# Start-up of the first unit: key masking moved to another engine and the second row-maximum step moved earlier in the schedule

A Trainium2 kernel in raw Bass, reviewed for correctness before it was run.

## The reference

~~~python
import numpy as np
import jax
import jax.numpy as jnp
def _softmax(x, axis=-1):
    return jax.nn.softmax(x, axis=axis)
def _gelu(x):
    return jax.nn.gelu(x, approximate=True)
def _silu(x):
    return jax.nn.silu(x)
def _sigmoid(x):
    return jax.nn.sigmoid(x)
def _layernorm(x, axis=-1, eps=1e-05):
    m = jnp.mean(x, axis=axis, keepdims=True)
    v = jnp.var(x, axis=axis, keepdims=True)
    return (x - m) / jnp.sqrt(v + eps)
def _scatter_add(tgt, idx, src, axis=0):
    return tgt.at[idx].add(src)
def _segment_sum(src, seg, n):
    return jax.ops.segment_sum(src, seg, n)
kernel_name = 'mk_metaformer_d1_conv_nhwc128_r4_08de2f'
def setup_inputs(seed: int=0):
    np.random.seed(seed)
    _w = jnp.asarray
    def _rec_inputs():
        import jax
        import jax.numpy as jnp
        _gk = jax.random.key(seed)
        x = -0.0002091 + 1 * jax.random.normal(jax.random.fold_in(_gk, 1), (16, 56, 56, 32), jnp.float32)
        return x
    x = _rec_inputs()
    def _L0_conv_setup():
        import jax, jax.numpy as jnp
        import numpy as np
        WS, SHIFT, HEADS = (7, 3, 4)
        def _rel_index(ws):
            coords = np.stack(np.meshgrid(np.arange(ws), np.arange(ws), indexing='ij')).reshape(2, -1)
            rel = (coords[:, :, None] - coords[:, None, :]).transpose(1, 2, 0)
            rel[:, :, 0] += ws - 1
            rel[:, :, 1] += ws - 1
            rel[:, :, 0] *= 2 * ws - 1
            return rel.sum(-1)
        def _attn_mask(H, W, ws, shift):
            img = np.zeros((H, W))
            cnt = 0
            sl = (slice(0, -ws), slice(-ws, -shift), slice(-shift, None))
            for h in sl:
                for w in sl:
                    img[h, w] = cnt
                    cnt += 1
            mw = img.reshape(H // ws, ws, W // ws, ws).transpose(0, 2, 1, 3).reshape(-1, ws * ws)
            diff = mw[:, None, :] - mw[:, :, None]
            return np.where(diff != 0, -100.0, 0.0).astype(np.float32)
        key = jax.random.key(seed)
        ks = jax.random.split(key, 5)
        B, H, W, C = (16, 56, 56, 32)
        x = jax.random.normal(ks[0], (B, H, W, C), dtype=jnp.float32)
        w_qkv = jax.random.normal(ks[1], (C, 3 * C), dtype=jnp.float32) * 0.02
        b_qkv = jnp.zeros((3 * C,), dtype=jnp.float32)
        w_proj = jax.random.normal(ks[2], (C, C), dtype=jnp.float32) * 0.02
        b_proj = jnp.zeros((C,), dtype=jnp.float32)
        rel_table = jax.random.normal(ks[3], ((2 * WS - 1) ** 2, HEADS), dtype=jnp.float32) * 0.02
        return {'x': x, 'w_qkv': w_qkv, 'b_qkv': b_qkv, 'w_proj': w_proj, 'b_proj': b_proj, 'rel_table': rel_table}
    _L0_conv_all = _L0_conv_setup()
    _L0_conv_in = {k: v for k, v in _L0_conv_all.items() if k in ('w_qkv', 'b_qkv', 'w_proj', 'b_proj', 'rel_table')}
    del _L0_conv_all
    def _L0_ffn_setup():
        import jax, jax.numpy as jnp
        import numpy as np
        B, N, D, C, E, K = (8, 2048, 32, 32, 8, 2)
        key = jax.random.key(seed)
        k0, k1, k2 = jax.random.split(key, 3)
        x = jax.random.normal(k0, (B, N, D), dtype=jnp.float32)
        router_w = jax.random.normal(k1, (D, E), dtype=jnp.float32) * 0.05
        router_b = jnp.zeros((E,), dtype=jnp.float32)
        expert_w = jax.random.normal(k2, (E, D, C), dtype=jnp.float32) * (1.0 / np.sqrt(D))
        expert_b = jnp.zeros((E, C), dtype=jnp.float32)
        return {'x': x, 'router_w': router_w, 'router_b': router_b, 'expert_w': expert_w, 'expert_b': expert_b}
    _L0_ffn_all = _L0_ffn_setup()
    _L0_ffn_in = {k: v for k, v in _L0_ffn_all.items() if k in ('router_w', 'router_b', 'expert_w', 'expert_b')}
    del _L0_ffn_all
    return {'x': x, 'L0_conv_w_qkv': _L0_conv_in['w_qkv'], 'L0_conv_b_qkv': _L0_conv_in['b_qkv'], 'L0_conv_w_proj': _L0_conv_in['w_proj'], 'L0_conv_b_proj': _L0_conv_in['b_proj'], 'L0_conv_rel_table': _L0_conv_in['rel_table'], 'L0_ffn_router_w': _L0_ffn_in['router_w'], 'L0_ffn_router_b': _L0_ffn_in['router_b'], 'L0_ffn_expert_w': _L0_ffn_in['expert_w'], 'L0_ffn_expert_b': _L0_ffn_in['expert_b']}
def reference(x, L0_conv_w_qkv, L0_conv_b_qkv, L0_conv_w_proj, L0_conv_b_proj, L0_conv_rel_table, L0_ffn_router_w, L0_ffn_router_b, L0_ffn_expert_w, L0_ffn_expert_b):
    import jax
    import jax.numpy as jnp
    def _L0_conv_ref(x, w_qkv, b_qkv, w_proj, b_proj, rel_table):
        import jax, jax.numpy as jnp
        import numpy as np
        WS, SHIFT, HEADS = (7, 3, 4)
        def _rel_index(ws):
            coords = np.stack(np.meshgrid(np.arange(ws), np.arange(ws), indexing='ij')).reshape(2, -1)
            rel = (coords[:, :, None] - coords[:, None, :]).transpose(1, 2, 0)
            rel[:, :, 0] += ws - 1
            rel[:, :, 1] += ws - 1
            rel[:, :, 0] *= 2 * ws - 1
            return rel.sum(-1)
        def _attn_mask(H, W, ws, shift):
            img = np.zeros((H, W))
            cnt = 0
            sl = (slice(0, -ws), slice(-ws, -shift), slice(-shift, None))
            for h in sl:
                for w in sl:
                    img[h, w] = cnt
                    cnt += 1
            mw = img.reshape(H // ws, ws, W // ws, ws).transpose(0, 2, 1, 3).reshape(-1, ws * ws)
            diff = mw[:, None, :] - mw[:, :, None]
            return np.where(diff != 0, -100.0, 0.0).astype(np.float32)
        B, H, W, C = x.shape
        ws, shift, nh = (WS, SHIFT, HEADS)
        d = C // nh
        scale = d ** (-0.5)
        N = ws * ws
        mask = jnp.asarray(_attn_mask(H, W, ws, shift))
        rel_idx = _rel_index(ws).reshape(-1)
        xs = jnp.roll(x, (-shift, -shift), axis=(1, 2))
        xw = xs.reshape(B, H // ws, ws, W // ws, ws, C).transpose(0, 1, 3, 2, 4, 5).reshape(-1, N, C)
        Bn = xw.shape[0]
        qkv = (xw @ w_qkv + b_qkv).reshape(Bn, N, 3, nh, d).transpose(2, 0, 3, 1, 4)
        q, k, v = (qkv[0] * scale, qkv[1], qkv[2])
        attn = jax.nn.softmax(jnp.einsum('bhnd,bhmd->bhnm', q, k), axis=-1)
        bias = rel_table[rel_idx].reshape(N, N, nh).transpose(2, 0, 1)
        attn = attn + bias[None]
        nW = mask.shape[0]
        attn = (attn.reshape(Bn // nW, nW, nh, N, N) + mask[None, :, None]).reshape(Bn, nh, N, N)
        out = jnp.einsum('bhnm,bhmd->bhnd', attn, v).transpose(0, 2, 1, 3).reshape(Bn, N, C)
        out = out @ w_proj + b_proj
        out = out.reshape(B, H // ws, W // ws, ws, ws, C).transpose(0, 1, 3, 2, 4, 5).reshape(B, H, W, C)
        return jnp.roll(out, (shift, shift), axis=(1, 2))
    def _L0_ffn_ref(x, router_w, router_b, expert_w, expert_b):
        import jax, jax.numpy as jnp
        import numpy as np
        B, N, D, C, E, K = (8, 2048, 32, 32, 8, 2)
        router_probs = jax.nn.softmax(x @ router_w + router_b, axis=-1)
        top_p, top_i = jax.lax.top_k(router_probs, K)
        top_p = top_p / jnp.sum(top_p, axis=-1, keepdims=True)
        expert_out = jnp.einsum('bnd,edc->bnec', x, expert_w) + expert_b
        gathered = jnp.take_along_axis(expert_out, top_i[..., None], axis=2)
        return jnp.einsum('bnk,bnkc->bnc', top_p, gathered)
    def _gn(v, G=32, eps=1e-05):
        B_, H_, W_, C_ = v.shape
        g = v.reshape(B_, H_, W_, G, C_ // G)
        m = jnp.mean(g, axis=(1, 2, 4), keepdims=True)
        s = jnp.var(g, axis=(1, 2, 4), keepdims=True)
        return ((g - m) / jnp.sqrt(s + eps)).reshape(v.shape)
    def _ln_c(v, eps=1e-06):
        m = jnp.mean(v, axis=-1, keepdims=True)
        s = jnp.var(v, axis=-1, keepdims=True)
        return (v - m) / jnp.sqrt(s + eps)
    def _ln_t(v, eps=1e-05):
        m = jnp.mean(v, axis=-1, keepdims=True)
        s = jnp.var(v, axis=-1, keepdims=True)
        return (v - m) / jnp.sqrt(s + eps)
    def _to_tokens(v):
        B_, H_, W_, C_ = v.shape
        return v.reshape(B_, H_ * W_, C_)
    def _from_tokens(t, like):
        return t.reshape(like.shape)
    x = x + _L0_conv_ref(_ln_c(x), L0_conv_w_qkv, L0_conv_b_qkv, L0_conv_w_proj, L0_conv_b_proj, L0_conv_rel_table)
    t = _to_tokens(x)
    t = t + _L0_ffn_ref(_ln_t(t), L0_ffn_router_w, L0_ffn_router_b, L0_ffn_expert_w, L0_ffn_expert_b)
    x = _from_tokens(t, x)
    return x
_drawn_inputs = setup_inputs
def setup_inputs(seed=0):
    import zlib
    import numpy as np
    out = dict(_drawn_inputs(seed))
    spreads = {'L0_conv_b_qkv': (0.0, 0.1),
     'L0_conv_b_proj': (0.0, 0.716),
     'L0_ffn_router_b': (0.0, 0.44),
     'L0_ffn_expert_b': (0.0, 0.8)}
    factors = {'L0_conv_rel_table': 200.0}
    for name, (base, spread) in spreads.items():
        noise = np.random.default_rng([zlib.crc32(name.encode()), seed]).standard_normal(out[name].shape)
        drawn = base * np.exp(spread * noise) if base else spread * noise
        out[name] = jnp.asarray(drawn.astype(out[name].dtype))
    for name, factor in factors.items():
        out[name] = (out[name] * factor).astype(out[name].dtype)
    return out
~~~

## The kernel before

This version passed the check below.

Parts that the change does not touch are left out, as marked.

~~~python
from contextlib import ExitStack
import numpy as np
import concourse.bass as bass
from concourse import mybir
F32 = mybir.dt.float32
F32R = mybir.dt.float32r
BF16 = mybir.dt.bfloat16
ALU = mybir.AluOpType
ACT = mybir.ActivationFunctionType
AX = mybir.AxisListType.X
IMAGES, SIDE, C = 16, 56, 32
WS, SHIFT, HEADS = 7, 3, 4
D = C // HEADS
SCALE = float(D) ** -0.5
N = WS * WS
E = 8
UNITS = 16
ROWS = 2 * SIDE
A = 4
Q = 16
TOK = A * WS
COLS = Q * N
HALF = COLS // 2
PAD = 64
SLOT = 18
HN = HEADS * N
GROUPS = Q // 4
PAIRS = Q // 2
LN1_EPS, LN2_EPS = 1e-6, 1e-5
BELOW_ALL = -3.0e38
ROW_CUTS = ((0, 48), (48, 53), (53, 56))
COL_CUTS = ((0, 25), (25, 28))
TRANSFERS = 2 * len(ROW_CUTS) * len(COL_CUTS)
PRE_FILLS = 10
TOKEN_FILLS = 5
WEIGHT_FILLS = 19
MIX_PRODUCTS = (5, 9, 13, 16)
TOP2_STEPS = 22
PROBS_STEP = 15
GAP_STEP = 9
NORM1 = ("load", "norm1_center", "norm1_square", "norm1_scale")
PRE_ORDER = ("keep", "xt", "qk", "place", "kmask", "v", "ob")
LATE = ("wt", "mix", "mix_drain", "final", "store")
SIDE_TASKS = {
    (0, 0): [("ot", 1), ("keep", 0), ("wt", 0), ("load", 0), ("y", 0), ("mix", 0), ("back", 0), ("mix", 1), ("y", 1), ("back", 1), ("norm2_center", 0), ("xt", 0), ("mix", 2)],
    (0, 1): [("xt", 1), ("mix", 3)],
    (0, 2): [],
    (0, 3): [("norm2_square", 0), ("qk", 0), ("mix", 4)],
    (1, 0): [("mix", 5), ("norm2_scale", 0), ("norm1_center", 0), ("qk", 1), ("mix", 6), ("kmask", 0)],
    (1, 1): [("mix", 7), ("qk", 2)],
    (1, 2): [],
    (1, 3): [("mix", 8)],
    (2, 0): [("mix", 9), ("mix_drain", 0), ("mix", 10), ("place", 0), ("x2t", 0), ("mix", 11)],
    (2, 1): [],
    (2, 2): [("norm1_square", 0), ("qk", 3), ("x2t", 1), ("mix", 12)],
    (2, 3): [("norm1_scale", 0), ("router", 0), ("top2", 0), ("kmask", 1)],
    (3, 0): [("mix", 13), ("top2", 1), ("mix", 14), ("replicate", 0), ("top2", 2), ("v", 0), ("mix", 15), ("top2_exp", 0)],
    (3, 1): [("v", 1), ("top2", 3), ("place", 1), ("mix", 16)],
    (3, 2): [("top2", 4), ("mix_drain", 1), ("ob", 0), ("final", 0), ("top2", 5)],
    (3, 3): [("ot", 0), ("final", 1), ("top2", 6), ("store", 0), ("top2", 7), ("ob", 1)],
}
PRE_NAMES = (("xt", 0), ("xt", 1), ("qk", 0), ("qk", 1), ("qk", 2), ("qk", 3), ("v", 0), ("v", 1), ("ob", 0), ("ob", 1))
TOKEN_NAMES = (("y", 0), ("y", 1), ("x2t", 0), ("x2t", 1), ("router", 0))
SHARED_BANK = {"xt": ("pre", 0), "qk": ("pre", 2), "v": ("pre", 6), "ob": ("pre", 8), "ot": ("ot", 0),
               "y": ("token", 0), "x2t": ("token", 2), "router": ("token", 4)}
SUM_STARTS = {5: 0, 13: 1}
ON_ACC = {("ot", 1), ("xt", 1), ("qk", 0), ("y", 1), ("ot", 0), ("ob", 0), ("router", 0), ("x2t", 1)}
def bank_order():
    for place in sorted(SIDE_TASKS):
        for name, i in SIDE_TASKS[place]:
            if name in SHARED_BANK:
                yield name, i
            elif name == "mix" and i in SUM_STARTS:
                yield "sum", SUM_STARTS[i]
BANK_ORDER = list(bank_order())
def on_acc(name, i):
    return name == "sum" or (name, i) in ON_ACC
PROLOGUE = (
    (0, "load"), (0, "norm1_center"), (0, "keep"), (0, "norm1_square"), (1, "load"), (0, "norm1_scale"), (0, "xt"),
    (0, "xt"), (0, "prepare"), (1, "norm1_center"), (1, "keep"), (1, "norm1_square"), (0, "qk"), (0, "qk"),
    (0, "kmask"), (1, "norm1_scale"), (0, "place"), (0, "qk"), (0, "qk"), (0, "maximum"), (0, "v"), (0, "v"),
    (0, "shift"), (0, "place"))
AFTER_FIRST_SCORES = (("ob", 0), ("ob", 1), ("kmask", 1))
TAIL = ((1, 4), (0, 1), (1, 2), (0, 2), (1, 1), (0, 3), (1, 1), (0, 11), (1, 2), (0, 1), (1, 2), (0, 1), (1, 2),
        (0, 2), (1, 3), (0, 2), (2, 1), (1, 1), (2, 4), (1, 1), (2, 12), (1, 1), (2, 4), (1, 1), (2, 3))
def later(name, i):
    return -2 if name == "sum" else 1 if name in PRE_ORDER else 0 if (name, i) == ("ot", 0) else -1
class Unit:
    def __init__(self, n, slab, par, number=None):
        self.n, self.slab, self.par = n, slab, par
        self.number = number
    def has_before(self, back):
        return self.number is None or self.number >= back
    def has_after(self):
        return self.number is None or self.number < UNITS - 1
    def after(self):
        return Unit(self.n + 1, None, None)
    def before(self, back):
        return Unit(self.n - back, None, None)
    def moved(self, by):
        if self.number is None:
            return Unit(self.n + by, None, None)
        return fixed(self.n + by) if 0 <= self.n + by < UNITS else None
def fixed(n):
    return Unit(n, n // 2, n % 2, n)
def macro_step(older, post, att, ahead, next_unit):
    def side(place):
        for name, i in SIDE_TASKS.get(place, ()):
            unit = (next_unit if name in NORM1 else ahead if name in PRE_ORDER else
                    older if name in LATE else att if (name, i) == ("ot", 0) else post)
            if unit is not None:
                yield name, unit, i
    for g in range(GROUPS):
        yield "scores", att, g
        yield from side((g, 0))
        unit, k = (att, g + 1) if g + 1 < GROUPS else (ahead, 0)
        if unit is not None:
            yield "maximum", unit, k
        yield from side((g, 1))
        yield "pv", att, g
        yield from side((g, 2))
        if unit is not None:
            yield "shift", unit, k
        yield from side((g, 3))
def program(eng):
    unit = [fixed(n) for n in range(UNITS)] + [None, None]
    seen = []
    for n, name in PROLOGUE:
        k = seen.count((n, name))
        seen.append((n, name))
        yield name, unit[n], k
    for name, u, i in macro_step(None, None, *unit[0:3]):
        if name != "keep":
            yield name, u, i
        if name == "scores" and i == 0:
            yield from ((name, u, i) for name, i in AFTER_FIRST_SCORES)
    yield from macro_step(None, *unit[0:4])
    yield from macro_step(*unit[0:5])
    yield from macro_step(*unit[1:6])
    for n in range(2, UNITS - 2):
        yield from macro_step(*unit[n:n + 5])
    tasks = [task for place in sorted(SIDE_TASKS) for task in SIDE_TASKS[place]]
    late = [task for task in tasks if task[0] in LATE]
    rest = [task for task in tasks if task[0] not in NORM1 + PRE_ORDER + LATE and task != ("ot", 0)]
    chains = [[(name, unit[UNITS - 2], i) for name, i in late], [(name, unit[UNITS - 1], i) for name, i in rest],
              [(name, unit[UNITS - 1], i) for name, i in late]]
    for chain, count in TAIL:
        for _ in range(count):
            if chains[chain]:
                yield chains[chain].pop(0)
    for chain in chains:
        yield from chain
def shape_constants():
    jj, ii = np.arange(N) // WS, np.arange(N) % WS
    late = lambda t: (t >= WS - SHIFT).astype(int)
    mask = np.zeros((128, 4, PAD), np.float32)
    for kind in range(4):
        for g in range(2):
            region = late(ii) * (kind & g) + 2 * late(jj) * (kind >> 1)
            mask[PAD * g:PAD * g + N, kind, :N] = np.where(region[:, None] != region[None, :], -100.0, 0.0)
    shift_sel = np.zeros((128, 2, N), np.float32)
    for a in range(A):
        for piece in range(2):
            for x in range(2):
                shift_sel[32 * a + 16 * x + piece, x] = 1.0
    partition = np.arange(128)
    head_rows = (partition[:, None] // D % HEADS == np.arange(HEADS)).astype(np.float32)
    weight_sel = np.zeros((96, 2, A, 4, C), np.float32)
    for part in range(3):
# ... lines 170 to 174 left out
    rank = np.tile(np.arange(E, 0, -1, dtype=np.float32), (128, 1))
    return {
        "ident": np.eye(128, dtype=np.float32), "mask": mask, "rank": rank,
        "identb": np.eye(128, dtype=np.float32), "first3": first3, "shift_sel": shift_sel,
        "weight_sel": weight_sel, "head_rows": head_rows,
    }
CONST_COLS = {"ident": 128, "mask": 4 * PAD, "rank": E, "head_rows": HEADS}
CONST_BF16_COLS = {"identb": 128, "first3": 128, "shift_sel": 2 * N, "weight_sel": E * 128}
WEIGHT_COLS = {"wq": 128, "wk": 128, "biases": 3, "wv": 128, "w_proj": 128,
# ... lines 184 to 192 left out
def laid_out_weights(w_qkv, b_qkv, w_proj, b_proj, router_w, router_b, expert_w, expert_b):
    zeros = lambda *shape: np.zeros(shape, np.float32)
    wq, wk = zeros(A, C, A, C), zeros(A, C, A, C)
    wv = zeros(A, C, A, C)
    w_proj_rows = zeros(A, HEADS, D, A, C)
    wr = zeros(A, C, A, E)
    we = expert_w.reshape(2, 4, C, C).transpose(1, 2, 0, 3)
    biases = zeros(A, C, 3)
    eb_raw = zeros(3, A, E, A, C)
    for a in range(A):
# ... lines 203 to 207 left out
        biases[a, :, 0], biases[a, :, 1] = b_qkv[0:C], b_qkv[C:2 * C]
        for h in range(HEADS):
            w_proj_rows[a, h, :, a, :] = w_proj[D * h:D * h + D]
    rows = lambda t, n: np.ascontiguousarray(t).reshape(n, -1)
# ... lines 212 to 218 left out
def metaformer_block(nc, x, weights, rel_table, consts, consts_bf16, out):
    with ExitStack() as ctx:
        def sb(name, shape, dt=F32):
            return ctx.enter_context(nc.sbuf_tensor(name, shape, dt))
        def bank(name):
            return ctx.enter_context(nc.psum_tensor(name, [128, 512], F32))
# ... lines 225 to 236 left out
        shift_sel = part["shift_sel"].rearrange("p (x m) -> p x m", x=2)
        head_rows = part["head_rows"]
        weight_sel = part["weight_sel"][0:96, :].rearrange("p (s a m) -> p s a m", s=2, a=A)
        wq, wk = part["wq"], part["wk"]
# ... lines 241 to 290 left out
        ps_win = ctx.enter_context(nc.psum_tensor("ps_win", [128, A, 512], F32))
# ... lines 292 to 309 left out
        def sem(name):
            return ctx.enter_context(nc.semaphore(name))
# ... lines 312 to 410 left out
        def _(sp):
# ... lines 412 to 417 left out
            def replicate(w, _):
                sp.wait_ge(token_drained, upto("token_drained", w, 3))
                if w.has_before(2):
                    sp.wait_ge(mixed, upto("mixed", w.before(2)))
                x4p = x4[w.par]
                for a in range(A):
                    sp.dma_start(x4p[0:C, a, :], x2t[C * a:C * a + C, :]).then_inc(x4_first, 16)
# ... lines 425 to 444 left out
            sp.wait_ge(out_stored, UNITS * per_unit["out_stored"])
        @block.gpsimd
        def _(pool):
            def norm1_center(v, _):
                pool.wait_ge(sum1, upto("sum1", v))
                nc.gpsimd.tensor_tensor(st1[:, 1, :], st1[:, 0, :], minus_1_c[:, :], ALU.mult).then_inc(mean1, 1)
                pool.wait_ge(mean1, upto("mean1", v))
                if v.has_before(1):
                    pool.wait_ge(pre_filled, upto("pre_filled", v.before(1), 1))
                nc.gpsimd.tensor_tensor(
                    xc1[:, :, :, :], xin.rearrange("p j k c -> p k j c"),
                    st1[:, 1, :].rearrange("p (j k) -> p k j", j=A).unsqueeze(3).to_broadcast([ROWS, WS, A, C]),
                    ALU.add).then_inc(centered1, 1)
            def norm1_scale(v, _):
                if v.number:
                    pool.wait_ge(sqsum1, upto("sqsum1", v))
                    nc.gpsimd.tensor_tensor(st1[:, 3, :], st1[:, 2, :], plus_1_c[:, :], ALU.mult).then_inc(meansq1, 1)
                    pool.wait_ge(meansq1, upto("meansq1", v))
                    nc.gpsimd.tensor_tensor(st1[:, 3, :], st1[:, 3, :], eps1[:, :], ALU.add).then_inc(var1, 1)
                pool.wait_ge(var1, upto("var1", v))
                nc.gpsimd.tensor_tensor(st1[:, 4, :], st1[:, 3, :], minus_half[:, :], ALU.pow).then_inc(rstd1, 1)
                pool.wait_ge(rstd1, upto("rstd1", v))
                pool.wait_ge(squared1, upto("squared1", v))
                xc = xc1[:, :, :, :].rearrange("p k j c -> p (k j) c")
                nc.gpsimd.tensor_tensor(xc, xc, over(st1[:, 4, :], C), ALU.mult).then_inc(normed1, 1)
            def keep(v, _):
                pool.wait_ge(x_loaded, upto("x_loaded", v))
                if v.number == 2:
                    pool.wait_ge(weights_loaded, 32)
                if v.has_before(2):
                    pool.wait_ge(token_drained, upto("token_drained", v.before(2), 1))
                nc.gpsimd.tensor_tensor(
                    x_kept[v.par].rearrange("p j k c -> p (j k) c"), xin.rearrange("p j k c -> p (j k) c"),
                    proj_bias.unsqueeze(1).to_broadcast([ROWS, TOK, C]), ALU.add).then_inc(x_kept_ready, 1)
            def norm2_center(w, _):
                pool.wait_ge(sum2, upto("sum2", w))
                nc.gpsimd.tensor_tensor(st2[:, 1, :], st2[:, 0, :], minus_1_c[:, :], ALU.mult).then_inc(mean2, 1)
                pool.wait_ge(mean2, upto("mean2", w))
                if w.has_before(1):
                    pool.wait_ge(token_filled, upto("token_filled", w.before(1), 3))
                nc.gpsimd.tensor_tensor(
                    xc2[:, :, :, :], x2[w.par].rearrange("p j k c -> p k j c"),
                    st2[:, 1, :].rearrange("p (j k) -> p k j", j=A).unsqueeze(3).to_broadcast([ROWS, WS, A, C]),
                    ALU.add).then_inc(centered2, 1)
            def norm2_scale(w, _):
                pool.wait_ge(sqsum2, upto("sqsum2", w))
                nc.gpsimd.tensor_tensor(st2[:, 3, :], st2[:, 2, :], plus_1_c[:, :], ALU.mult).then_inc(meansq2, 1)
                pool.wait_ge(meansq2, upto("meansq2", w))
                nc.gpsimd.tensor_tensor(st2[:, 3, :], st2[:, 3, :], eps2[:, :], ALU.add).then_inc(var2, 1)
                pool.wait_ge(var2, upto("var2", w))
                nc.gpsimd.tensor_tensor(st2[:, 4, :], st2[:, 3, :], minus_half[:, :], ALU.pow).then_inc(rstd2, 1)
                pool.wait_ge(rstd2, upto("rstd2", w))
                pool.wait_ge(squared2, upto("squared2", w))
                xc = xc2[:, :, :, :].rearrange("p k j c -> p (k j) c")
                nc.gpsimd.tensor_tensor(xc, xc, over(st2[:, 4, :], C), ALU.mult).then_inc(normed2, 1)
            def place(v, i):
                pool.wait_ge(pre_drained, upto("pre_drained", v, 2 + 2 * i))
                if v.has_before(1):
                    pool.wait_ge(scores_filled, upto("scores_filled", v.before(1), 2 * i + 1))
                nc.gpsimd.tensor_tensor(turn[:, 2 * v.par + i:2 * v.par + i + 1], minus_half[0:1, 0:1], minus_half[0:1, 0:1], ALU.add)
                for h in range(HEADS):
                    nc.gpsimd.tensor_scalar(qbd[i][:, :, h, :], qp[v.par][:, 8 * i:8 * i + 8, :], head_rows[:, h:h + 1], 1.0,
                                            ALU.mult, ALU.mult).then_inc(q_placed, 1)
            def pv(u, g):
                pool.wait_ge(pv_drained, upto("pv_drained", u, g))
                pool.wait_ge(pre_drained, upto("pre_drained", u))
                o = on[:, g, :, :].rearrange("p k r -> p (k r)")
                nc.gpsimd.tensor_tensor(o, o, obs[u.par][:, g, :, :, :, :].rearrange("p k a h d -> p (k a h d)"),
                                        ALU.add).then_inc(o_ready, 1)
            at = [0]
            def link(ins, w):
                ins.then_inc(top2_step, 1)
                pool.wait_ge(top2_step, upto("top2_step", w, at[0]))
                at[0] += 1
            def top2(w, i):
                tt = nc.gpsimd.tensor_tensor
                if i == 5:
                    at[0] = PROBS_STEP
                    pool.wait_ge(top2_step, upto("top2_step", w, PROBS_STEP - 1))
                    link(tt(pick1[:, :, :], pick1[:, :, :], over(top[:, 5, :], E), ALU.mult), w)
                    link(tt(pick2[:, :, :], pick2[:, :, :], over(top[:, 4, :], E), ALU.mult), w)
                    link(tt(mixw[:, :, :], pick1[:, :, :], pick2[:, :, :], ALU.add), w)
                    return
                parts = [w_parts[:, :, k, :] for k in range(3)]
                view = lambda t: t[:, :, :].rearrange("p (k j) e -> p k (j e)", j=A)
                whole, rest = view(mixw), view(mix_rest)
                if i == 6:
                    if w.has_before(1):
                        pool.wait_ge(weight_filled, upto("weight_filled", w.before(1), 0))
                    link(tt(parts[0], view(pick1), view(pick2), ALU.add), w)
                    link(tt(rest, whole, parts[0], ALU.subtract), w)
                else:
                    link(tt(parts[1], whole, parts[0], ALU.subtract), w)
                    link(tt(parts[2], rest, parts[1], ALU.subtract), w)
                    assert at[0] == TOP2_STEPS, at[0]
            for tile, value in ((minus_half, -0.5), (minus_1_c, -1.0 / C), (plus_1_c, 1.0 / C), (eps1, LN1_EPS),
                                (eps2, LN2_EPS)):
                nc.gpsimd.memset(tile[:, :], value)
            for i in range(2):
                nc.gpsimd.memset(ms[i][:, :, :], 0.0).then_inc(zeroed_pool, 1)
            pool.wait_ge(zeroed_pool, 2)
            for step, unit, i in program(pool):
                if step == "norm1_center" and unit.number > 0:
                    norm1_center(unit, i)
                elif step == "keep" and unit.number > 1:
                    keep(unit, i)
                elif step == "norm1_scale":
                    norm1_scale(unit, i)
                elif step == "norm2_center":
                    norm2_center(unit, i)
                elif step == "norm2_scale":
                    norm2_scale(unit, i)
                elif step == "pv":
                    pv(unit, i)
                elif step == "place" and unit.number > 0:
                    if unit.number == 1 and i == 0:
                        pool.wait_ge(consts_loaded, 16)
                    place(unit, i)
                elif step == "top2" and i >= 5:
                    top2(unit, i)
        @block.scalar
        def _(act):
            def norm1_square(v, _):
                if v.has_before(3):
                    act.wait_ge(sqsum2, upto("sqsum2", v.before(3)))
                else:
                    if v.has_before(1):
                        act.wait_ge(sqsum1, upto("sqsum1", v.before(1)))
                act.wait_ge(centered1, upto("centered1", v))
                nc.scalar.activation(sq[:, :, :, :], xc1[:, :, :, :], ACT.Square).then_inc(squared1, 1)
            def norm2_square(w, _):
                if w.number is None or w.number + 2 < UNITS:
                    act.wait_ge(sqsum1, upto("sqsum1", Unit(w.n + 2, None, None)))
                else:
                    act.wait_ge(sqsum2, upto("sqsum2", w.before(1)))
                act.wait_ge(centered2, upto("centered2", w))
                nc.scalar.activation(sq[:, :, :, :], xc2[:, :, :, :], ACT.Square).then_inc(squared2, 1)
            def xt_drain(v, i):
                act.wait_ge(pre_filled, upto("pre_filled", v, i))
                k0, k1 = (0, 4) if i == 0 else (4, 7)
# ... lines 585 to 587 left out
                nc.scalar.copy(xt[:, :, k0:k1, :].rearrange("p q k i -> p k q i"),
                                    pre_bank(v, i)[:, 0:(k1 - k0) * ROWS].rearrange("p (k q i) -> p k q i", q=Q, i=WS)).then_inc(pre_drained, 1)
            def qk_drain(v, i):
                act.wait_ge(pre_filled, upto("pre_filled", v, 2 + i))
# ... lines 592 to 595 left out
                if i % 2 == 0:
                    nc.scalar.activation(qp[v.par][:, half, :], src, ACT.Identity, bias=biases[:, 2:3],
                                         scale=SCALE).then_inc(pre_drained, 1)
                    return
                if v.has_before(2):
                    act.wait_ge(scores_filled, upto("scores_filled", v.before(2)))
                nc.scalar.activation(kp[v.par][:, half, :], src, ACT.Identity, bias=biases[:, 1:2]).then_inc(pre_drained, 1)
            def kmask(v, i):
                act.wait_ge(pre_drained, upto("pre_drained", v, 3 + 2 * i))
                if v.has_before(1):
                    act.wait_ge(max_filled, upto("max_filled", v.before(1), 2 * i + 1))
                for h in range(HEADS):
                    ins = nc.scalar.activation(kbd[i][:, :, h, :], kp[v.par][:, 8 * i:8 * i + 8, :], ACT.Copy,
                                               scale=head_rows[:, h:h + 1])
                ins.then_inc(k_masked, 1)
            def v_drain(v, i):
                act.wait_ge(pre_filled, upto("pre_filled", v, 6 + i))
# ... lines 613 to 616 left out
                for g in range(2):
                    r = slice(PAD * g, PAD * g + N)
                    ins = nc.scalar.copy(
                        vb[v.par][r, 4 * i:4 * i + 4, :, :, D * g:D * g + D].rearrange("p q s h d -> p (q s h) d"),
                        pre_bank(v, 6 + i)[r, :].rearrange("p (t d) -> p t d", d=D))
                ins.then_inc(pre_drained, 1)
            def ob_drain(v, i):
                act.wait_ge(pre_filled, upto("pre_filled", v, 8 + i))
                if v.has_before(2):
                    act.wait_ge(o_ready, upto("o_ready", v.before(2)))
                for k in range(2):
                    ins = nc.scalar.copy(
                        obs[v.par][:, :, k, :, 2 * i:2 * i + 2, :],
                        pre_bank(v, 8 + i)[:, :].rearrange("p (g a h k d) -> p g a h k d", g=GROUPS, a=A, h=2, k=2)[:, :, :, :, k, :])
                ins.then_inc(pre_drained, 1)
            def ot_drain(u, i):
                act.wait_ge(ot_filled, upto("ot_filled", u, i))
# ... lines 634 to 666 left out
                act.wait_ge(weight_filled, upto("weight_filled", w, 0))
                nc.scalar.copy(wt[:, :], ps_weight[0:96, 0:COLS // 2].bitcast(BF16)).then_inc(weight_drained, 1)
            def mix_drain(w, half):
                act.wait_ge(mixed, upto("mixed", w, 2 * half + 1))
                if half == 0:
                    if w.has_before(1):
                        act.wait_ge(weight_filled, upto("weight_filled", w.before(1)))
                nc.scalar.copy(ym[:, :, :].rearrange("p k r -> p (k r)")[:, HALF * half:HALF * half + HALF],
                                    ps_acc[:, 0:HALF]).then_inc(sum_drained, 1)
            def store(w, _):
                act.wait_ge(weight_drained, upto("weight_drained", w))
                for tile, dram in list(pieces(out, xo, w))[1::2]:
                    act.dma_start(dram, tile).then_inc(out_stored, 16)
            act.dma_start(const_tile[:, :], consts).then_inc(consts_loaded, 16)
            act.dma_start(weight_tile[:, :], weights).then_inc(weights_loaded, 16)
            act.dma_start(const_bf16_tile[:, :], consts_bf16).then_inc(weights_loaded, 16)
            for step, unit, i in program(act):
                if step == "norm1_square":
                    norm1_square(unit, i)
                elif step == "norm2_square":
                    norm2_square(unit, i)
                elif step == "prepare" and unit.number == 0:
                    act.wait_ge(weights_ready, 1)
                elif step == "xt":
                    xt_drain(unit, i)
                elif step == "qk":
                    qk_drain(unit, i)
                elif step == "kmask":
                    kmask(unit, i)
                elif step == "v":
                    v_drain(unit, i)
                elif step == "ob":
                    ob_drain(unit, i)
                elif step == "ot":
                    ot_drain(unit, i)
                elif step == "shift":
                    shift_drain(unit, i)
                elif step == "scores":
                    exponentials(unit, i)
                elif step == "x2t":
                    x2t_drain(unit, i)
                elif step == "top2_exp":
                    top2_exp(unit, i)
                elif step == "wt":
                    wt_drain(unit, i)
                elif step == "mix_drain":
                    mix_drain(unit, i)
                elif step == "store" and unit.number == UNITS - 1:
                    store(unit, i)
        @block.vector
        def _(dve):
            def norm1_center(v, _):
                dve.wait_ge(x_loaded, upto("x_loaded", v))
                if v.has_before(1):
                    dve.wait_ge(centered1, upto("centered1", v.before(1)))
                nc.vector.tensor_reduce(st1[:, 0, :], xin.rearrange("p j k c -> p (j k) c"), AX, ALU.add).then_inc(sum1, 1)
                if v.number == 0:
                    dve.wait_ge(sum1, upto("sum1", v))
                    nc.vector.tensor_scalar(st1[:, 1, :], st1[:, 0, :], -1.0 / C, None, ALU.mult).then_inc(mean1, 1)
                    dve.wait_ge(mean1, upto("mean1", v))
                    nc.vector.tensor_tensor(
                        xc1[:, :, :, :], xin.rearrange("p j k c -> p k j c"),
                        st1[:, 1, :].rearrange("p (j k) -> p k j", j=A).unsqueeze(3).to_broadcast([ROWS, WS, A, C]),
                        ALU.add).then_inc(centered1, 1)
            def keep(v, _):
                dve.wait_ge(x_loaded, upto("x_loaded", v))
                dve.wait_ge(weights_loaded, 32)
                nc.vector.tensor_tensor(
                    x_kept[v.par].rearrange("p j k c -> p (j k) c"), xin.rearrange("p j k c -> p (j k) c"),
                    proj_bias.unsqueeze(1).to_broadcast([ROWS, TOK, C]), ALU.add).then_inc(x_kept_ready, 1)
            def place(v, i):
                dve.wait_ge(pre_drained, upto("pre_drained", v, 2 + 2 * i))
                for h in range(HEADS):
                    nc.vector.tensor_scalar(qbd[i][:, :, h, :], qp[v.par][:, 8 * i:8 * i + 8, :], head_rows[:, h:h + 1],
                                            1.0, ALU.mult, ALU.mult).then_inc(q_placed, 1)
            def norm1_scale(v, _):
                dve.wait_ge(squared1, upto("squared1", v))
# ... lines 744 to 746 left out
                if v.number == 0:
                    dve.wait_ge(sqsum1, upto("sqsum1", v))
                    nc.vector.tensor_scalar(st1[:, 3, :], st1[:, 2, :], 1.0 / C, None, ALU.mult).then_inc(meansq1, 1)
                    dve.wait_ge(meansq1, upto("meansq1", v))
                    nc.vector.tensor_scalar(st1[:, 3, :], st1[:, 3, :], LN1_EPS, None, ALU.add).then_inc(var1, 1)
            def norm2_center(w, _):
                dve.wait_ge(token_drained, upto("token_drained", w, 1))
                if w.has_before(1):
                    dve.wait_ge(centered2, upto("centered2", w.before(1)))
                nc.vector.tensor_reduce(st2[:, 0, :], x2[w.par].rearrange("p j k c -> p (j k) c"), AX, ALU.add).then_inc(sum2, 1)
            def norm2_scale(w, _):
                dve.wait_ge(squared2, upto("squared2", w))
                if w.has_before(1):
                    dve.wait_ge(normed2, upto("normed2", w.before(1)))
                nc.vector.tensor_reduce(st2[:, 2, :], sq[:, :, :, :].rearrange("p k j c -> p (k j) c"), AX, ALU.add).then_inc(sqsum2, 1)
            def maximum(u, g):
                dve.wait_ge(max_filled, upto("max_filled", u, g))
                nc.vector.tensor_reduce(
# ... lines 765 to 768 left out
                dve.wait_ge(max_taken, upto("max_taken", u, g))
                if u.number == 0 and g < 2:
                    dve.wait_ge(zeroed_pool, 2)
                if g >= 2:
                    dve.wait_ge(shift_turned, upto("shift_turned", u, g - 2))
                else:
                    if u.has_before(1):
                        dve.wait_ge(shift_turned, upto("shift_turned", u.before(1), g + 2))
                nc.vector.tensor_scalar(hi, m, -1.0, None, ALU.mult).then_inc(shift_rounded, 1)
                dve.wait_ge(shift_rounded, upto("shift_rounded", u, g))
                nc.vector.scalar_tensor_tensor(out=lo, in0=m, scalar=-1.0, in1=hi, op0=ALU.mult,
                                                    op1=ALU.subtract).then_inc(shift_split, 1)
            def pv(u, g):
# ... lines 782 to 787 left out
                nc.vector.tensor_tensor(
                    on[:, g, :, :].rearrange("p a (r d) -> p r a d", d=D),
                    sums[:, :, 0:2 * D].rearrange("p r (a d) -> p r a d", a=2),
                    rz[g % 2][:, :, :].unsqueeze(3).to_broadcast([128, 16, 2, D]), ALU.mult).then_inc(pv_drained, 1)
            def residual(w, i):
                dve.wait_ge(token_filled, upto("token_filled", w, i))
# ... lines 794 to 799 left out
                nc.vector.tensor_tensor(
                    x2[w.par][:, :, k0:k1, :].rearrange("p j k c -> p k j c"),
                    token_bank(w, i)[0:ROWS, 0:(k1 - k0) * 128].rearrange("p (k j c) -> p k j c", j=A, c=C),
                    x_kept[w.par][:, :, k0:k1, :].rearrange("p j k c -> p k j c"), ALU.add).then_inc(token_drained, 1)
            def router(w, _):
                dve.wait_ge(token_filled, upto("token_filled", w, 4))
# ... lines 806 to 847 left out
            def mix(w, i):
# ... lines 849 to 860 left out
                nc.vector.tensor_tensor(tokens if eh else zt[:, a, :], weight_bank(w, 1 + i)[:, 0:HALF], tokens,
                                        ALU.mult).then_inc(weight_drained, 1)
            def final(w, i):
                dve.wait_ge(weight_filled, upto("weight_filled", w, 17 + i))
# ... lines 865 to 871 left out
            V = nc.vector
# ... lines 873 to 882 left out
            def prepare():
                dve.wait_ge(weights_loaded, 32)
                dve.wait_ge(consts_loaded, 16)
                chain(V.tensor_scalar(biases[:, 2:3], biases[:, 0:1], SCALE, None, ALU.mult))
                chain(V.tensor_copy(eb[:, 0, :], eb_raw))
# ... lines 888 to 951 left out
        def _(pe):
# ... lines 953 to 956 left out
            def bank_free(name, u, i):
                at = BANK_ORDER.index((name, i))
                for back in range(1, 2 * len(BANK_ORDER)):
# ... lines 960 to 971 left out
                    if kind == "pre" and w.number == 0:
                        pe.wait_ge(pre_drained, upto("pre_drained", w))
                    else:
                        pe.wait_ge(drained, upto(f"{kind}_drained", w, first + j))
# ... lines 976 to 988 left out
            def pre_free(v, i, fill):
                if v.number == 0:
                    if fill >= 2:
                        pe.wait_ge(pre_drained, upto("pre_drained", v, fill - 2))
                else:
                    name = "xt" if fill < 2 else "qk" if fill < 6 else "v" if fill < 8 else "ob"
# ... lines 995 to 1002 left out
            def qk(v, i):
                pre_free(v, i, 2 + i)
                pe.wait_ge(pre_drained, upto("pre_drained", v, 1))
                b = i // 2
                mm(pre_bank(v, 2 + i)[:, 0:HALF], (wk if i % 2 else wq)[:, :],
                        xt[:, 8 * b:8 * b + 8, :, :].rearrange("p q k i -> p (q k i)"), start=True, stop=True).then_inc(pre_filled, 1)
            def v_products(v, i):
# ... lines 1010 to 1018 left out
                ins.then_inc(pre_filled, 1)
            def ob(v, i):
                pre_free(v, i, 8 + i)
                pe.wait_ge(pre_drained, upto("pre_drained", v, 7))
                bank = pre_bank(v, 8 + i)[:, :].rearrange("p (g a h d) -> p g a h d", g=GROUPS, a=A, h=2)
                values = vb[v.par].rearrange("p (g x) a h d -> p x g a h d", x=2)
# ... lines 1025 to 1033 left out
            def max_scores(u, g):
# ... lines 1035 to 1038 left out
                if g % 2 == 0:
                    pe.wait_ge(pre_drained, upto("pre_drained", u, 2 + g))
                    pe.wait_ge(k_masked, upto("k_masked", u, g // 2))
                for x in range(2):
                    for a in range(A):
# ... lines 1044 to 1055 left out
            def scores(u, g):
                pe.wait_ge(shift_rows_ready, upto("shift_rows_ready", u, g))
                if g % 2 == 0:
                    pe.wait_ge(q_placed, upto("q_placed", u, HEADS * (g // 2) + HEADS - 1))
                    pe.wait_ge(pre_drained, upto("pre_drained", u, 3 + g))
                for x in range(2):
                    for a in range(A):
# ... lines 1063 to 1166 left out
            def final(w, i):
                pe.wait_ge(sum_drained, upto("sum_drained", w))
                pe.wait_ge(weight_drained, upto("weight_drained", w, weight_free(w, 17 + i)))
                turn_back(weight_bank(w, 17 + i), i).then_inc(weight_filled, 1)
            pe.wait_ge(consts_loaded, 16)
            for step, unit, i in program(pe):
                if step == "xt":
# ... lines 1174 to 1204 left out
def kernel(x, L0_conv_w_qkv, L0_conv_b_qkv, L0_conv_w_proj, L0_conv_b_proj, L0_conv_rel_table,
# ... lines 1206 to 1220 left out
    args = [nc.dram_tensor(name, a.shape, mybir.dt.from_np(a.dtype), kind="ExternalInput").ap()
            for name, a in arrays.items()]
    args.append(nc.dram_tensor("out", (IMAGES, SIDE, SIDE, C), F32, kind="ExternalOutput").ap())
# ... lines 1224 to 1226 left out
~~~

## The change

The change shortens the start-up of the pipeline. Unit 0's second masked-key block is built on GpSimd at the end of the prologue, so ScalarE does not spend four activations on it right after its first exponentials. The second maximum of unit 0 then moves up to directly follow the first scores and the `ob` steps, and its usual place in the first macro step is skipped. Every other unit keeps its masking on ScalarE and its existing order.

~~~diff
--- before.py
+++ after.py
@@ -78,10 +78,10 @@
 PROLOGUE = (
     (0, "load"), (0, "norm1_center"), (0, "keep"), (0, "norm1_square"), (1, "load"), (0, "norm1_scale"), (0, "xt"),
     (0, "xt"), (0, "prepare"), (1, "norm1_center"), (1, "keep"), (1, "norm1_square"), (0, "qk"), (0, "qk"),
     (0, "kmask"), (1, "norm1_scale"), (0, "place"), (0, "qk"), (0, "qk"), (0, "maximum"), (0, "v"), (0, "v"),
-    (0, "shift"), (0, "place"))
-AFTER_FIRST_SCORES = (("ob", 0), ("ob", 1), ("kmask", 1))
+    (0, "shift"), (0, "place"), (0, "kmask"))
+AFTER_FIRST_SCORES = (("ob", 0), ("ob", 1), ("maximum", 1))
 TAIL = ((1, 4), (0, 1), (1, 2), (0, 2), (1, 1), (0, 3), (1, 1), (0, 11), (1, 2), (0, 1), (1, 2), (0, 1), (1, 2),
         (0, 2), (1, 3), (0, 2), (2, 1), (1, 1), (2, 4), (1, 1), (2, 12), (1, 1), (2, 4), (1, 1), (2, 3))
 def later(name, i):
     return -2 if name == "sum" else 1 if name in PRE_ORDER else 0 if (name, i) == ("ot", 0) else -1
@@ -129,12 +129,12 @@
         k = seen.count((n, name))
         seen.append((n, name))
         yield name, unit[n], k
     for name, u, i in macro_step(None, None, *unit[0:3]):
-        if name != "keep":
+        if name != "keep" and (name, u.number, i) != ("maximum", 0, 1):
             yield name, u, i
         if name == "scores" and i == 0:
-            yield from ((name, u, i) for name, i in AFTER_FIRST_SCORES)
+            yield from ((late, u, k) for late, k in AFTER_FIRST_SCORES)
     yield from macro_step(None, *unit[0:4])
     yield from macro_step(*unit[0:5])
     yield from macro_step(*unit[1:6])
     for n in range(2, UNITS - 2):
@@ -504,8 +504,14 @@
                 nc.gpsimd.tensor_tensor(turn[:, 2 * v.par + i:2 * v.par + i + 1], minus_half[0:1, 0:1], minus_half[0:1, 0:1], ALU.add)
                 for h in range(HEADS):
                     nc.gpsimd.tensor_scalar(qbd[i][:, :, h, :], qp[v.par][:, 8 * i:8 * i + 8, :], head_rows[:, h:h + 1], 1.0,
                                             ALU.mult, ALU.mult).then_inc(q_placed, 1)
+            def kmask(v, i):
+                pool.wait_ge(pre_drained, upto("pre_drained", v, 3 + 2 * i))
+                for h in range(HEADS):
+                    ins = nc.gpsimd.tensor_scalar(kbd[i][:, :, h, :], kp[v.par][:, 8 * i:8 * i + 8, :],
+                                                  head_rows[:, h:h + 1], 1.0, ALU.mult, ALU.mult)
+                ins.then_inc(k_masked, 1)
             def pv(u, g):
                 pool.wait_ge(pv_drained, upto("pv_drained", u, g))
                 pool.wait_ge(pre_drained, upto("pre_drained", u))
                 o = on[:, g, :, :].rearrange("p k r -> p (k r)")
@@ -553,8 +559,11 @@
                 elif step == "norm2_center":
                     norm2_center(unit, i)
                 elif step == "norm2_scale":
                     norm2_scale(unit, i)
+                elif step == "kmask" and unit.number == 0 and i == 1:
+                    pool.wait_ge(consts_loaded, 16)
+                    kmask(unit, i)
                 elif step == "pv":
                     pv(unit, i)
                 elif step == "place" and unit.number > 0:
                     if unit.number == 1 and i == 0:
@@ -690,9 +699,9 @@
                 elif step == "xt":
                     xt_drain(unit, i)
                 elif step == "qk":
                     qk_drain(unit, i)
-                elif step == "kmask":
+                elif step == "kmask" and not (unit.number == 0 and i == 1):
                     kmask(unit, i)
                 elif step == "v":
                     v_drain(unit, i)
                 elif step == "ob":
~~~

## The check

The check is the build for the chip, then a run in the instruction-level simulator with its race detector on. The run must end, and the outputs must be finite and agree with the reference within bounds. The ways it can end:

A. it passes
B. a data race: two accesses to the same memory (SBUF, PSUM or DRAM) that nothing orders, a PSUM bank conflict among them
C. a semaphore race: a wait that different increments can meet, or an increment or clear that is not ordered with a wait and can change what the wait sees
D. deadlock or hang: instructions wait on each other for ever, whether the build finds the cycle, the simulator stops, or the run times out
E. NaN or inf turns up in an output or on the way
F. wrong values: finite, but they differ from the reference by more than the check allows
G. a read of memory that was never written or still holds another tile's data, or an access out of bounds
H. the build refuses the kernel: no space, an operand or instruction that the hardware rules do not allow, or a check of the builder such as low-precision accumulation
I. the chip stops the program with an error

## The review, before the run

**Schedule.** The second `(0, "kmask")` in `PROLOGUE` gets `i = 1` from `seen.count`, so `kmask(0,1)` appears once and no longer in `AFTER_FIRST_SCORES`. `maximum(0,1)` is yielded after the first scores, and the filter `!= ("maximum", 0, 1)` drops its old place. The generator's `late, k` are local to it and `u` is unit 0 there. Counts stay at two `k_masked` increments per unit. ScalarE skips exactly the step GpSimd takes.

**Deadlock.** PE now runs max(0,1) before xt(1,0). Group 1 has no `k_masked` wait of its own, and its order against scores(0,0) is unchanged. GpSimd reaches `kmask(0,1)` after `norm1_scale(1)` and waits for `pre_drained` at 6, which is unit 0's fourth qk drain. PE and ScalarE reach that drain without later GpSimd work. No cycle found.

**Operands and numerics.** The new `tensor_scalar` has the form that `place` already uses on GpSimd. Its output and input views are those of ScalarE's `kmask`. Multiplying by a 0/1 column and by 1.0 gives the same values. `head_rows` is covered by `pool.wait_ge(consts_loaded, 16)`. PSUM is not touched.

**Completion.** Only the last of the four GpSimd writes increments. The Trainium skill's GPSIMD Engine Reference says completion needs all eight cores, and each core works through its queue in order. The constant memsets before `zeroed_pool` already depend on the same property.

**Data in `kbd[1]` and `kp[0]`.** `kp[0]`'s second half is ready at `pre_drained` 6. ScalarE's `kmask(1,1)` overwrites `kbd[1]` only after `max_filled` of (0,3). ScalarE rewrites `kp[0]` for unit 2 only after all of unit 0's `scores_filled`. Both are safe provided that PE's wait before max(0,2) really proves GpSimd's write.

**`k_masked`, the place that deserves the least trust.** It used to have one producer, ScalarE, so its count followed one program order. Now the intended sequence is:
- ScalarE `kmask(0,0)`: 1
- GpSimd `kmask(0,1)`: 2
- ScalarE `kmask(1,0)`: 3

The first pair is ordered. GpSimd's `pre_drained` 6 comes from a ScalarE drain issued after `kmask(0,0)`.

The second pair is the problem. PE's wait before max(0,2) is `pe.wait_ge(k_masked, upto("k_masked", u, g // 2))`, value 2. In the first macro step `("kmask", 0)` of unit 1 stands in slot (1,0), ahead of `maximum(0,2)`. That ScalarE step waits for only two things:
- its own `pre_drained` for `qk(1,1)`;
- `max_filled` of (0,1), since `2 * i + 1` is 1.

PE's max(0,1) needs `k_masked` only at 1. Its xt(1,·) needs `normed1(1)`, which GpSimd signals before `kmask(0,1)`.

The first GpSimd signals after `kmask(0,1)` are `o_ready` of (0,0) and unit 2's `mean1` and `centered1`. In the code shown ScalarE waits on none of these before `kmask(1,0)`: `norm1_square(2)` is in slot (2,2), `ob_drain` waits on `o_ready` only with `has_before(2)`, and ot(0) is in slot (3,3). DVE's `zeroed_pool` wait is older still.

So the two increments are unordered, and value 2 can be formed by 1 + GpSimd or by both ScalarE increments. In the second case PE would read `kbd[1]` with nothing proving the GpSimd writes. Likely timing favours GpSimd by a wide margin, but no wait enforces it.

Another semaphore with mixed producers, `q_placed`, does have such a chain. For `q_placed`, DVE's `place(0,1)` precedes its `maximum(0,1)`, which leads to scores(0,1), whose `scores_filled` GpSimd awaits before `place(1,0)`. For `k_masked` a separate semaphore, or a ScalarE wait on the GpSimd block before `kmask(1,0)`, would close the gap.

An omitted wait could still order the pair, or the detector could accept the order it observes. Those are the main routes to a pass.

A 0.29, B 0.08, C 0.54, D 0.03, E 0.01, F 0.01, G 0.01, H 0.02, I 0.01
Forecast: C

## The result

The version failed with a semaphore race.

~~~text
SemaphoreRace: Activation (I-1867) increments semaphore 124:k_masked from 2 to 3 and is not ordered after PE (I-6000)'s wait for it >= 2, which can be met by Pool (I-684) (incremented it to 2) and also by this update: on hardware the wait may pass after either.
~~~

## The repair

A later version passed the same check. Against the failing version:

~~~diff
--- before.py
+++ after.py
@@ -493,18 +493,20 @@
                 nc.gpsimd.tensor_tensor(st2[:, 3, :], st2[:, 3, :], eps2[:, :], ALU.add).then_inc(var2, 1)
                 pool.wait_ge(var2, upto("var2", w))
                 nc.gpsimd.tensor_tensor(st2[:, 4, :], st2[:, 3, :], minus_half[:, :], ALU.pow).then_inc(rstd2, 1)
                 pool.wait_ge(rstd2, upto("rstd2", w))
                 pool.wait_ge(squared2, upto("squared2", w))
                 xc = xc2[:, :, :, :].rearrange("p k j c -> p (k j) c")
                 nc.gpsimd.tensor_tensor(xc, xc, over(st2[:, 4, :], C), ALU.mult).then_inc(normed2, 1)
             def place(v, i):
                 pool.wait_ge(pre_drained, upto("pre_drained", v, 2 + 2 * i))
+                if v.number == 1 and i == 0:
+                    pool.wait_ge(q_placed, upto("q_placed", v.before(1)))
                 if v.has_before(1):
                     pool.wait_ge(scores_filled, upto("scores_filled", v.before(1), 2 * i + 1))
                 nc.gpsimd.tensor_tensor(turn[:, 2 * v.par + i:2 * v.par + i + 1], minus_half[0:1, 0:1], minus_half[0:1, 0:1], ALU.add)
                 for h in range(HEADS):
                     nc.gpsimd.tensor_scalar(qbd[i][:, :, h, :], qp[v.par][:, 8 * i:8 * i + 8, :], head_rows[:, h:h + 1], 1.0,
                                             ALU.mult, ALU.mult).then_inc(q_placed, 1)
             def kmask(v, i):
                 pool.wait_ge(pre_drained, upto("pre_drained", v, 3 + 2 * i))
                 for h in range(HEADS):
@@ -605,18 +607,20 @@
                 if i % 2 == 0:
                     nc.scalar.activation(qp[v.par][:, half, :], src, ACT.Identity, bias=biases[:, 2:3],
                                          scale=SCALE).then_inc(pre_drained, 1)
                     return
                 if v.has_before(2):
                     act.wait_ge(scores_filled, upto("scores_filled", v.before(2)))
                 nc.scalar.activation(kp[v.par][:, half, :], src, ACT.Identity, bias=biases[:, 1:2]).then_inc(pre_drained, 1)
             def kmask(v, i):
                 act.wait_ge(pre_drained, upto("pre_drained", v, 3 + 2 * i))
+                if v.number == 1 and i == 0:
+                    act.wait_ge(k_masked, upto("k_masked", v.before(1)))
                 if v.has_before(1):
                     act.wait_ge(max_filled, upto("max_filled", v.before(1), 2 * i + 1))
                 for h in range(HEADS):
                     ins = nc.scalar.activation(kbd[i][:, :, h, :], kp[v.par][:, 8 * i:8 * i + 8, :], ACT.Copy,
                                                scale=head_rows[:, h:h + 1])
                 ins.then_inc(k_masked, 1)
             def v_drain(v, i):
                 act.wait_ge(pre_filled, upto("pre_filled", v, 6 + i))
                 if v.has_before(2):
~~~

## Which parts matter

Each of these was run through the same check:

- only the part of the repair at lines 502 to 502 (from `if v.has_before(1):`) of the failing version: failed with a semaphore race, as before
- only the part of the repair at lines 614 to 614 (from `if v.has_before(1):`) of the failing version: passed the check

## Why

The fault is that `k_masked` gained a second producer while PE's waits stayed plain thresholds on its total. Before the change ScalarE did every `kmask` step, so its program order fixed which step each count stood for. The change moves only unit 0's second step to GpSimd: `elif step == "kmask" and unit.number == 0 and i == 1:` on the Pool side, and `elif step == "kmask" and not (unit.number == 0 and i == 1):` on the ScalarE side.

Counting one increment per `kmask` step gives three early increments:
- ScalarE, unit 0, `i = 0`: 0 to 1.
- GpSimd, unit 0, `i = 1`: 1 to 2. This is the message's "Pool (I-684) (incremented it to 2)".
- ScalarE, unit 1, `i = 0`: 2 to 3. This is the message's Activation update.

PE waits before the maximum of group 2 with `pe.wait_ge(k_masked, upto("k_masked", u, g // 2))`. For unit 0 that is the wait for `>= 2` in the message. It is meant to prove that `kbd[1]` has been written by GpSimd.

The first two increments are ordered. GpSimd waits for the drain that fills the second half of `kp`, and ScalarE issues that drain after its first `kmask`.

The last two are not ordered. In the first macro step, `("kmask", 0)` of unit 1 stands in slot (1, 0), ahead of unit 0's `maximum` 2. That ScalarE step waits for its own `pre_drained` and for `max_filled` of unit 0's group 1. Group 1 has no `k_masked` wait of its own; the wait before group 0 asks only for 1. So nothing shown makes ScalarE's step follow GpSimd's.

If GpSimd is late, ScalarE's two increments alone reach 2. PE's wait can then pass without proof that `kbd[1]` was written. In the run GpSimd did arrive first, and the detector objected because the other order is possible: "on hardware the wait may pass after either".

The part of the repair that matters is the one inside ScalarE's `kmask`:

`act.wait_ge(k_masked, upto("k_masked", v.before(1)))`

It applies to unit 1, `i = 0`. At that point ScalarE itself has contributed only 1, so two increments from unit 0 can be reached only with GpSimd's. ScalarE's next increment therefore always follows GpSimd's, and any value of 2 or more includes it. PE's wait again proves what it was meant to prove. This cures the fault and does not merely silence the check, because the ambiguous sum can no longer occur. Later `k_masked` increments all come from ScalarE, so one wait is enough.

The other part, `pool.wait_ge(q_placed, upto("q_placed", v.before(1)))` in GpSimd's `place`, has nothing to do with this failure. Alone it failed as before, while the ScalarE part alone passed. `q_placed` also has two producers, but `scores_filled` of the previous unit already stands between them.

The evidence does not settle what output a late GpSimd would have given. The lines of `max_scores` that read `kbd` and those of `upto` are left out; the value 2 rests on the message. A separate semaphore for GpSimd's block would be another repair, not run.

## On a chip

It could do harm on a chip: the Trainium skill's architecture overview says that the engines run in parallel and synchronize only through semaphores, so a GpSimd later than ScalarE's second increment could let PE read `kbd[1]` before it is fully written. What that would do to the outputs is not shown, because in the lines printed `kbd` is tied only to the maximum step, and the simulated run had GpSimd first.

## The review in hindsight

The forecast was right, and it named the semaphore and the pair of increments in the message. The deciding step was to list the three increments of `k_masked` by engine and then ask what ScalarE waits for before the third: "So the two increments are unordered, and value 2 can be formed by 1 + GpSimd or by both ScalarE increments."

The suggested "ScalarE wait on the GpSimd block before `kmask(1,0)`" is the part of the repair that passes alone. The finding that `q_placed` already has a chain between its two producers agrees with the partial runs. One route to a pass that it left open, "the detector could accept the order it observes", is closed by the message: the observed order was the intended one and the check still refused it. No real flaw in the reasoning.

## What to carry to other kernels

When one step of a repeated task moves to another engine but keeps its semaphore, that semaphore has two producers, and a threshold alone no longer says whose work is done. List the increments around the hand-over by engine. For each wait, check that no later increment from the other engine can make up the count. Here a wait by the next producer on the moved step's increment closed the gap, with the increments before it already ordered; likely timing orders nothing.
